# A change to a kernel

A Trainium2 kernel in raw Bass. Each change is traced through the code before it is run; then its result is given, and at the end why.

## The inputs

From the reference program:

~~~python
kernel_name = 'mk_decoder_postln_d1_seqx_r4_5c2a32'
~~~

The reference program's inputs, by name, type and shape:

~~~text
x: float32 [16, 112, 256]
ctx_2048: float32 [16, 375, 512]
mask_BxS2_if0: int32 [16, 375]
L0_attn_W_in: float32 [1024, 256]
L0_attn_conv_w: float32 [512, 4]
L0_attn_conv_b: float32 [512]
L0_attn_log_dt: float32 [512]
L0_attn_log_A_real: float32 [512, 8]
L0_attn_A_imag: float32 [512, 8]
L0_attn_C_re: float32 [512, 8]
L0_attn_C_im: float32 [512, 8]
L0_attn_D: float32 [512]
L0_attn_W_out: float32 [256, 512]
L0_xattn_W_in: float32 [256, 256]
L0_xattn_b_in: float32 [256]
L0_xattn_g_res: float32 [256]
L0_xattn_g_init: float32 [512]
L0_ffn_Wr: float32 [8, 256]
L0_ffn_br: float32 [8]
L0_ffn_W1: float32 [8, 1024, 256]
L0_ffn_b1: float32 [8, 1024]
L0_ffn_W2: float32 [8, 256, 1024]
L0_ffn_b2: float32 [8, 256]
~~~

## The kernel

This version passes the check below. Parts that the changes do not touch are left out, as marked.

~~~python
from contextlib import ExitStack
import math
import numpy as np
import concourse.bass as bass
from concourse import mybir
F32 = mybir.dt.float32
BF16 = mybir.dt.bfloat16
I32 = mybir.dt.int32
ALU = mybir.AluOpType
ACT = mybir.ActivationFunctionType
AX_X = mybir.AxisListType.X
NB, L, D = 16, 112, 256
H, MODES, TAPS = 512, 8, 4
C, PATCHES = 512, 375
NE, FF = 8, 1024
T = NB * L
P = 128
HT = H // P
DT = D // P
FT = FF // P
NC = 4
CB = NB // NC
CW = CB * L
NFFT = 2 * L
PT, PP = 3, 125
# ... lines 26 to 31 stand in the diff
DECAY = -math.log(-math.expm1(LOGP))
BCOEF = math.exp(LOGP)
MAGIC = 1.5 * 2.0 ** 23
TWO_PI_BELOW = 6.283185
PAST = 1.0e4
def constant_columns():
    t = np.arange(L)
    parts = {}
    def put(name, a):
        full = np.zeros((P, a.shape[1]), np.float32)
        full[:a.shape[0]] = a
        parts[name] = full
    put("ident", np.eye(P))
    put("iota", np.tile(np.arange(P), (P, 1)))
    put("part", np.arange(P)[:, None])
    lags = list(LO * np.arange(LA)) + list(range(LO)) + [0.5]
    put("lags", np.tile(np.array(lags), (P, 1)))
# ... lines 49 to 51 left out
    put("low_reset", np.tile((np.arange(LO) > 0).astype(float), (P, NB)))
    put("eps", np.tile(np.array([EPS, EPS_R]), (P, 1)))
# ... lines 54 to 56 left out
    zero0 = (t > 0).astype(float)
    put("f_re", cos)
    f_im = -sin
    f_im[:, 0] = nyquist
    put("f_im", f_im)
    put("f_im0", -sin * zero0)
    f_d = cos.copy()
    f_d[:, 0] = nyquist
    put("f_d", f_d)
    g_re = 2 * cos / NFFT
    g_re[0] = 1.0 / NFFT
    put("g_re", g_re)
    g_im = -2 * sin / NFFT
    g_im[0] = nyquist / NFFT
    put("g_im", g_im)
# ... lines 72 to 81 stand in the diff
        at[name] = (n, n + a.shape[1])
        n += a.shape[1]
    return at, np.concatenate(list(parts.values()), axis=1)
def need(engine, semaphore, value):
    if not (isinstance(value, int) and value <= 0):
        engine.wait_ge(semaphore, value)
def decoder_layer(nc, ins, out):
    at, _ = constant_columns()
    n_const = max(b for _, b in at.values())
    NLAG = LA + LO + 1
    with ExitStack() as ctx:
        def sb(name, shape, dt=F32):
            return ctx.enter_context(nc.sbuf_tensor(name, shape, dt))
        def sem(name):
            return ctx.enter_context(nc.semaphore(name))
        x2_rows = nc.dram_tensor("x2_rows", (T + 1, D), F32, kind="Internal").ap()
        ps = ctx.enter_context(nc.psum_tensor("ps", [P, 8, 512], F32))
        class Region:
            def __init__(self, tensor, words):
                self.tensor, self.words, self.used = tensor, words, 0
            def cut(self, words, rows=P):
                self.used += words
                assert self.used <= self.words, (self.used, self.words)
                return self.tensor[0:rows, self.used - words:self.used]
        consts = sb("consts", [P, n_const])
        n_early = at["eps"][1]
        def const(name, rows=P):
            a, b = at[name]
            return consts[0:rows, a:b]
        ident = const("ident")
        ones16 = sb("ones16", [P, P], BF16)
        tri16 = sb("tri16", [L, L], BF16)
        iota16 = sb("iota16", [L, P], BF16)
# ... lines 115 to 120 left out
        logits = sb("logits", [L, NB * NE])
# ... lines 122 to 143 left out
        hits_at = r.used
        r.cut(5 * PATCHES)
        k_prods.append(w1_flat[:, hits_at:hits_at + n_prod])
        lens = w1_flat[0:NB, hits_at:hits_at + PATCHES].bitcast(I32)
        ends = w1_flat[0:NB, hits_at + PATCHES:hits_at + 5 * PATCHES].rearrange("b (s n) -> b s n", s=4)
        assert hits_at >= 3 * DT * FF
        ends_t = r.cut(PT * NB, PP)
        pad_row = r.cut(D, 1)
        assert r.used >= 3 * DT * FF
        z_late = NE * DT * FF - 2 * CB * HT * L
        assert r.used <= z_late
        fall = k_prods[3][0:L, 0:T]
        dt_count, recip_count, mag_count = [], [], []
# ... lines 157 to 162 stand in the diff
        w_out = r.cut(HT * D).rearrange("p (k d) -> p k d", k=HT)
        spec = r.cut(3 * H, L).rearrange("p (s h) -> p s h", s=3)
        shared = sb("shared", [P, 2048])
        plug = shared[0:L, 0:T]
        decay = shared[0:L + 1, 0:T]
        b2 = shared[:, :].rearrange("p (e d) -> p e d", e=NE)
        N_B = 14544
        stage_b = sb("stage_b", [P, N_B])
        r = Region(stage_b, N_B)
        def two(words, rows=P):
            return r.cut(2 * words, rows).rearrange("p (r n) -> p r n", r=2)
        z_parts = [r.cut(2 * CB * HT * L), w1_flat[:, z_late:NE * DT * FF]]
        conv_acc = r.cut(2 * CW).rearrange("p (r n) -> p r n", r=2)
# ... lines 176 to 183 stand in the diff
        x1_pre, x1_r = two(D, L), two(D, L)
        x1_t, x2_t = two(DT * L), two(DT * L)
        u = two(D, L + 1)
# ... lines 187 to 189 left out
        q = Region(stage_b[:, late:late + 1848], 1848)
# ... lines 191 to 200 left out
        cs = small_b[0:L, 36:38]
        cs_eps = small_b[0:L, 38:40]
        rr = [small_b[:, 60 + 2 * n:62 + 2 * n] for n in range(2)]
# ... lines 204 to 230 stand in the diff
        loaded = {k: sem("loaded_" + k) for k in (
            "consts_early", "consts", "ssm", "w_in_x", "w_in_z", "conv", "w_out", "lens", "small", "b2", "w1", "w2", "pad")}
        hid_loaded = [sem(f"hid_loaded{c}") for c in range(NC)]
        digit_step, pick_set, at_ps, mark_set, at_set = (
            sem(s) for s in ("digit_step", "pick_set", "at_ps", "mark_set", "at_set"))
        ones_set, tri_set = sem("ones_set"), sem("tri_set")
        b_step, ends_ps, ends_sb, hits_set, count_ps = (
            sem(s) for s in ("b_step", "ends_ps", "ends_sb", "hits_set", "count_ps"))
        plug_set, fall_step, decay_set, decay_kept = (
            sem(s) for s in ("plug_set", "fall_step", "decay_set", "decay_kept"))
        k_exp, k_pool, k_phase, k_recip, k_sin, k_prod_set, k_sum = (
            sem(s) for s in ("k_exp", "k_pool", "k_phase", "k_recip", "k_sin", "k_prod_set", "k_sum"))
        kern_ps, kern_sb, spec_ps, spec_set = (sem(s) for s in ("kern_ps", "kern_sb", "spec_ps", "spec_set"))
        in_ps, acc_set, tap_set, conv_done, act_x, xt_ps, xt_set = (
            sem(s) for s in ("in_ps", "acc_set", "tap_set", "conv_done", "act_x", "xt_ps", "xt_set"))
        dft_ps, prod_set, y_set, z_ps, z_set, idft_ps, gate_set, out_ps = (
            sem(s) for s in ("dft_ps", "prod_set", "y_set", "z_ps", "z_set", "idft_ps", "gate_set", "out_ps"))
        x_loaded = [sem(f"x_loaded{q}") for q in range(2)]
        c_loaded = [sem(f"c_loaded{q}") for q in range(2)]
        pre_set, bn1_set, mv1_set, nr1_step, r1_set, x1r_set, x1_set = (
            sem(s) for s in ("pre_set", "bn1_set", "mv1_set", "nr1_step", "r1_set", "x1r_set", "x1_set"))
        sq_set, cs_step, cs_set, u_set, one_set = (
            sem(s) for s in ("sq_set", "cs_step", "cs_set", "u_set", "one_set"))
        gains_set = sem("gains_set")
        x1t_ps, x1t_set, cross_ps, sum2_set = (
            sem(s) for s in ("x1t_ps", "x1t_set", "cross_ps", "sum2_set"))
        bn2_set, mv2_set, nr2_step, r2_set, x2_set = (
            sem(s) for s in ("bn2_set", "mv2_set", "nr2_step", "r2_set", "x2_set"))
# ... lines 259 to 266 stand in the diff
        rows_out = [sem(f"rows_out{q}") for q in range(4)]
        rt_ps, rt_set, w1_now_set, ht_ps, ht_set, f_ps = (
            sem(s) for s in ("rt_ps", "rt_set", "w1_now_set", "ht_ps", "ht_set", "f_ps"))
        fb_set, fs_set, fbn_set, fmv_set, fn_step, fr_set, y_done = (
            sem(s) for s in ("fb_set", "fs_set", "fbn_set", "fmv_set", "fn_step", "fr_set", "y_done"))
        index_set, g_index_set = sem("index_set"), sem("g_index_set")
# ... lines 273 to 284 left out
        def f_steps(engine, step, finish=None):
# ... lines 286 to 291 left out
            used = engine.value_load(tile_expert[0:1, TILES:TILES + 1], min_val=TPE, max_val=TILES)
# ... lines 293 to 318 left out
                need(engine, s, v)
        K_PHASE = 4
        UNITS = HT * NC
# ... lines 322 to 327 stand in the diff
        @block.sync
        def _(sp):
            sp.dma_start(lens, ins["lens"]).then_inc(loaded["lens"], 16)
            sp.dma_start(consts[:, 0:n_early], ins["consts"][:, 0:n_early]).then_inc(loaded["consts_early"], 16)
            sp.dma_start(w_in[:, :, 0:H], ins["w_in"][:, :, 0:H]).then_inc(loaded["w_in_x"], 16)
            def load_hid(c):
                sp.dma_start(hid_t[:, :, c * CW:(c + 1) * CW], ins["x_t"][:, :, c * CW:(c + 1) * CW])\
                  .then_inc(hid_loaded[c], 16)
            load_hid(0)
            for dst, name in ((conv_w, "conv_w"), (conv_b, "conv_b"), (d_skip, "d_skip")):
                sp.dma_start(dst, ins[name]).then_inc(loaded["conv"], 16)
            sp.dma_start(w_in[:, :, H:2 * H], ins["w_in"][:, :, H:2 * H]).then_inc(loaded["w_in_z"], 16)
            for c in range(1, NC):
                load_hid(c)
            sp.dma_start(consts[:, n_early:], ins["consts"][:, n_early:]).then_inc(loaded["consts"], 16)
            sp.dma_start(w_out, ins["w_out"]).then_inc(loaded["w_out"], 16)
            for dst, name in ((w_x[:, :, :], "w_x"), (g_res[:, :], "g_res"), (w_r[:, :, :], "w_r"),
# ... lines 345 to 347 left out
                sp.dma_start(dst, ins[name]).then_inc(loaded["small"], 16)
            sp.dma_start(b_r[:, :], ins["b_r"].to_broadcast([L, NE])).then_inc(loaded["small"], 16)
            sp.dma_start(g_init[:, :], ins["g_init"].to_broadcast([L, D])).then_inc(loaded["small"], 16)
            sp.wait_ge(pad_set, 1)
            sp.dma_start(x2_rows[T:T + 1, :], pad_row).then_inc(loaded["pad"], 16)
# ... lines 353 to 356 left out
            def step(pair, q):
                b, par, half = seq(pair, q, 4)
                if b is not None:
                    sp.wait_ge(x2_set, b + 1)
                    sp.dma_start(x2_rows[bass.ds(b * L, L), :], x2[:, par, :]).then_inc(x2_stored[par], 16)
                b, par, half = seq(pair, q, 1)
                if b is not None:
                    sp.wait_ge(dft_ps, b + 1)
# ... lines 365 to 371 left out
                need(sp, u_set, b - 1)
                need(sp, sq_set, b - 1)
                sp.dma_start(ctx_sb[:, par, :], ins["ctx"][b, :, :]).then_inc(c_loaded[par], 16)
                need(sp, pre_set, b - 1)
                sp.dma_start(x_res[:, par, :], ins["x"][b, :, :]).then_inc(x_loaded[par], 16)
                if isinstance(b, int) and b == 0:
                    sp.wait_ge(spec_set, HT)
                    sp.wait_ge(xt_ps, HT * NC)
                    sp.wait_ge(loaded["pad"], 16)
                if b >= PRO:
                    sp.wait_ge(decay_set, 1)
                if b <= 12:
                    load_w1(b, 10 if b == 12 else 0)
            b_steps(sp, step)
            sp.wait_ge(out_ps, NB)
# ... lines 387 to 395 stand in the diff
            g = nc.gpsimd
            g.memset(ones16[:, :], 1.0).then_inc(ones_set, 1)
            g.memset(pad_row, 0.0).then_inc(pad_set, 1)
            g.memset(small_b, 1.0).then_inc(one_set, 1)
            pool.wait_ge(loaded["consts_early"], 16)
            g.tensor_copy(pick, ident[0:LA, 0:LA].unsqueeze(2).to_broadcast([LA, LA, L])).then_inc(pick_set, 1)
            g.tensor_scalar(below, const("iota", LA)[:, 0:LA].unsqueeze(2).to_broadcast([LA, LA, L]),
                            const("part", LA), None, ALU.is_gt).then_inc(pick_set, 1)
            done = 0
            def link(ins_):
                nonlocal done
                done += 1
                ins_.then_inc(k_pool, 1)
                pool.wait_ge(k_pool, done)
            def mul(o, a, b):
                link(g.tensor_tensor(o, a, b, ALU.mult))
            def add(o, a, b):
# ... lines 413 to 485 left out
            for h in range(HT):
                if h == HT - 1:
                    pool.wait_ge(ends_sb, 1)
                g.tensor_tensor(k_prods[h].rearrange("p (a c m) -> p a c m", a=LA, c=LO),
                                modes_c[:, h].unsqueeze(1).to_broadcast([P, LA, LO, 2 * MODES]),
                                modes_a[:, h].unsqueeze(2).to_broadcast([P, LA, LO, 2 * MODES]), ALU.mult)\
                 .then_inc(k_prod_set, 1)
            m_half = const("m_half", L)
            pool.wait_ge(loaded["consts"], 16)
            g.tensor_copy(tri16[:, :], const("earlier", L)).then_inc(tri_set, 1)
            g.tensor_copy(iota16[:, :], const("iota", L)).then_inc(tri_set, 1)
            pool.wait_ge(loaded["small"], 16 * 9)
            for k in range(DT):
                g.tensor_scalar(w_x[:, k, :], w_x[:, k, :], g_res[:, k:k + 1], (1 + EPS) ** -0.5, ALU.mult, ALU.mult)\
# ... lines 500 to 506 stand in the diff
                    need(pool, decay_kept, b - 3)
                    g.tensor_tensor(cs_eps, cs, const("eps", L)[:, 0:1].to_broadcast([L, 2]), ALU.add).then_inc(cs_step, 1)
                    pool.wait_ge(cs_step, half + 1)
                    g.tensor_tensor(rr[half % 2][0:L, :], cs_eps, m_half.to_broadcast([L, 2]), ALU.pow).then_inc(cs_set, 1)
                b, par, half = seq(pair, q, 0)
                if b is not None:
                    pool.wait_ge(prod_set, b + 1)
                    need(pool, idft_ps, b)
                    g.tensor_tensor(y_spec[:, 0, :], prod[:, 0, :], prod[:, 1, :], ALU.subtract)
                    g.tensor_tensor(y_spec[:, 1, :], prod[:, 2, :], prod[:, 3, :], ALU.add).then_inc(y_set, 1)
                b, par, half = seq(pair, q, 2)
                if b is not None:
# ... lines 519 to 521 left out
                    g.tensor_tensor(ve[par][:, 0:2], var.to_broadcast([L, 2]), const("eps", L), ALU.add).then_inc(nr1_step, 1)
                    pool.wait_ge(nr1_step, 2 * b + 1)
                    g.tensor_tensor(n_[:, 0:2], ve[par][:, 0:2], m_half.to_broadcast([L, 2]), ALU.pow).then_inc(nr1_step, 1)
                    apart(pool, (nr1_step, 2 * b + 2))
                    g.tensor_scalar(n_[:, 2:4], n_[:, 0:2], mean, -1.0, ALU.mult, ALU.mult).then_inc(r1_set, 1)
                b, par, half = seq(pair, q, 3)
                if b is not None:
                    mean, var, n_ = mv[1][par][:, 0:1], mv[1][par][:, 1:2], nr[1][par]
                    pool.wait_ge(mv2_set, b + 1)
                    need(pool, x2_set, b - 1)
                    g.tensor_tensor(ve[par][:, 2:3], var, const("eps", L)[:, 0:1], ALU.add).then_inc(nr2_step, 1)
                    pool.wait_ge(nr2_step, 2 * b + 1)
# ... lines 534 to 539 stand in the diff
                            const("seq_first_mT", L).unsqueeze(2).to_broadcast([L, NB, TILES]), ALU.mult)\
             .then_inc(parts_set, 1)
            m_half_f = const("m_half")
            last_token = pool.to_reg(T - 1)
            def take_index(i, place):
                g.tensor_copy(g_index[:, place, :], token_of[:, bass.ds(i, 1)]).then_inc(g_index_set, 1)
            def gather(place, index):
                g.indirect_dma_start(rows[:, place, :], None, x2_rows, bass.IndirectOffsetOnAxis(
                    ap=index, axis=0)).then_inc(rows_loaded[place], 16)
            pool.wait_ge(token_set, 1)
            pool.wait_ge(loaded["pad"], 16)
            for i in range(F_AHEAD):
                gather(i, token_of[:, i:i + 1])
            def f_step(group, q, tiles=TILES):
# ... lines 554 to 584 left out
        def _(act):
# ... lines 586 to 722 left out
            def f_step(group, q, tiles=TILES):
# ... lines 724 to 728 left out
                if i is not None:
# ... lines 730 to 732 left out
                    for m in range(FT):
                        last = a.activation(h_t[:, par, m * P:(m + 1) * P],
# ... lines 735 to 743 left out
            a.activation(token_parts[:, :, 1, :], in_tile, ACT.Copy, scale=const("part", L)).then_inc(parts_set, 1)
# ... lines 745 to 748 left out
        def _(dve):
# ... lines 750 to 781 left out
            def a_step(c, h):
# ... lines 783 to 787 left out
                for back in range(1, TAPS):
                    tap = TAPS - 1 - back
                    ins_ = v.scalar_tensor_tensor(acc[:, :, back:L], raw[:, :, 0:L - back],
# ... lines 791 to 795 left out
                    else:
                        ins_.then_inc(conv_done, 1)
# ... lines 798 to 803 left out
            for h in range(HT):
# ... lines 805 to 808 left out
                v.tensor_tensor(kern[:, h, 0:1], kern[:, h, 0:1], d_skip[:, h:h + 1], ALU.add).then_inc(k_sum, 1)
            dve.wait_ge(ends_sb, 1)
            hi, lo = digits[:, 0, :], digits[:, 1, :]
            v.tensor_scalar(hi, ends_t, 1 / LO, 0.5 / LO - 0.5, ALU.mult, ALU.add).then_inc(digit_step, 1)
            dve.wait_ge(digit_step, 1)
            v.tensor_scalar(hi, hi, MAGIC, MAGIC, ALU.add, ALU.subtract).then_inc(digit_step, 1)
            dve.wait_ge(digit_step, 2)
            v.scalar_tensor_tensor(lo, hi, -float(LO), ends_t, ALU.mult, ALU.add).then_inc(digit_step, 1)
            dve.wait_ge(digit_step, 3)
            n_ends = PT * NB
            for o, digit, base in ((hit_hi[:, :, 0:LA], hi, LA), (hit_lo, lo, LO)):
                v.tensor_tensor(o, const("iota", PP)[:, 0:base].unsqueeze(1).to_broadcast([PP, n_ends, base]),
                                digit.unsqueeze(2).to_broadcast([PP, n_ends, base]), ALU.is_equal)\
                 .then_inc(hits_set, 1)
# ... lines 823 to 829 stand in the diff
                    dve.wait_ge(spec_set, HT)
                    need(dve, y_set, b)
# ... lines 832 to 837 stand in the diff
                    dve.wait_ge(mark_set, 1)
                    v.tensor_tensor_scan(ends_at, const("low_reset", LA), marks, 0.0, ALU.mult, ALU.add).then_inc(at_set, 1)
                b, par, half = seq(pair, q, 2)
                if b is not None:
                    dve.wait_ge(c_loaded[par], 16 * (half + 1))
                    dve.wait_ge(gains_set, DT + 1)
                    need(dve, cross_ps, b - 1)
                    v.tensor_tensor(u[0:L, par, :], ctx_sb[:, par, 0:D], g_init[:, :], ALU.mult).then_inc(u_set, 1)
                b, par, half = seq(pair, q, 1)
                if b is not None:
                    dve.wait_ge(idft_ps, b + 1)
                    dve.wait_ge(z_set, HT * (b // CB + 1))
                    need(dve, out_ps, b - 1)
                    v.tensor_tensor(gated[:, par, :], ps[:, 3, 0:HT * L], z_chunk(b // CB)[:, b % CB].rearrange("p h t -> p (h t)"), ALU.mult)\
                     .then_inc(gate_set, 1)
                b, par, half = seq(pair, q, 2)
                if b is not None:
# ... lines 855 to 857 left out
                    v.tensor_tensor(x1_pre[:, par, :], ps[0:L, 4, 0:D], x_res[:, par, :], ALU.add).then_inc(pre_set, 1)
# ... lines 859 to 863 left out
                if b is not None:
# ... lines 865 to 868 left out
                    v.tensor_tensor(s2, ps[0:L, 6, 0:D], x1[:, par, :], ALU.add).then_inc(sum2_set, 1)
# ... lines 870 to 872 left out
                    v.bn_aggr(mv[1][par], bn[1]).then_inc(mv2_set, 1)
                b, par, half = seq(pair, q, 4)
                if b is not None:
# ... lines 876 to 881 stand in the diff
                    v.scalar_tensor_tensor(plug, plug, const("part", L), fall, ALU.is_ge, ALU.mult)\
                     .then_inc(decay_set, 1)
            b_steps(dve, step)
            done = 0
            def link(ins_):
                nonlocal done
# ... lines 888 to 947 stand in the diff
            dve.wait_ge(loaded["b2"], 16)
            dve.wait_ge(loaded["w1"], 16 * NB)
            def take_w1(i, place):
                e = dve.value_load(tile_expert[0:1, bass.ds(i, 1)], min_val=0, max_val=NE - 1)
                need(dve, ht_ps, i - 1)
                v.tensor_copy(w1_now[place % 2], w1[:, e, :, :]).then_inc(w1_now_set, 1)
            take_w1(0, 0)
            def f_step(group, q, tiles=TILES):
# ... lines 956 to 983 left out
        def _(pe):
# ... lines 985 to 987 left out
            for k in range(PT):
                last = m.transpose(ps[0:PP, 6, k * NB:(k + 1) * NB], ends[:, 2, k * PP:(k + 1) * PP],
                                   ident[0:NB, 0:NB])
            last.then_inc(ends_ps, 1)
            def a_in(c, h):
                unit = HT * c + h
                need(pe, conv_done, unit - HT + 1)
                for k in range(DT):
                    last_ = m.matmul(ps[:, h, 0:CW], w_in[:, k, h * P:(h + 1) * P],
                                     hid_t[:, k, bass.ds(c * CW, CW)], start=(k == 0), stop=(k == DT - 1))
                last_.then_inc(in_ps, 1)
            def a_turn(unit, h):
                pe.wait_ge(act_x, unit + 1)
                need(pe, xt_set, unit - 1)
                for b in range(CB):
                    last_ = m.transpose(ps[0:L, 4 + h % 2, b * P:(b + 1) * P],
# ... lines 1004 to 1012 left out
            def a_gate(unit):
                need(pe, z_set, unit - 1)
                for k in range(DT):
                    last_ = m.matmul(ps[:, z_bank(unit), 0:CW], w_in[:, k, H + unit % HT * P:H + (unit % HT + 1) * P],
# ... lines 1017 to 1019 left out
            def marks_of():
                pe.wait_ge(hits_set, 2)
                for b in range(NB):
                    for k in range(PT):
                        last_ = m.matmul(ps[0:LA, 4, b * LO:(b + 1) * LO], hit_hi[:, k * NB + b, 0:LA],
# ... lines 1025 to 1027 left out
            def counts(pair):
# ... lines 1029 to 1031 left out
                for n in range(2 * pair, min(2 * pair + 2, LA)):
                    o = ps[0:L, count_bank(n), n % 2 * NB * LO:(n % 2 + 1) * NB * LO]
                    last_ = m.matmul(o, pick[:, n, :], ends_at, start=True, stop=(n == 0))
                    if n > 0:
                        last_ = m.matmul(o.rearrange("p (b c) -> p b c", b=NB), below[:, n, :], full, start=False,
# ... lines 1037 to 1061 left out
            def kernel_spectrum(h):
# ... lines 1063 to 1065 left out
                for s, name in enumerate(("f_re", "f_im0", "f_d")):
                    last = m.matmul(ps[0:L, 1 + s, tile], const(name, L), kern_t[:, tile], start=True, stop=True)
                last.then_inc(spec_ps, 1)
# ... lines 1069 to 1079 left out
            transform(0, 0)
            a_gate(9)
            marks_of()
# ... lines 1083 to 1088 stand in the diff
                if (pair, q) == (0, 1):
                    a_gate(11)
                    a_gate(12)
# ... lines 1092 to 1100 left out
                if b is not None:
                    pe.wait_ge(y_set, b + 1)
                    need(pe, gate_set, b)
                    for h in range(HT):
                        for s, name in enumerate(("g_re", "g_im")):
                            last_ = m.matmul(ps[:, 3, h * L:(h + 1) * L], y_spec[:, s, h * P:(h + 1) * P],
                                             const(name, L), start=(s == 0), stop=(s == 1))
                    last_.then_inc(idft_ps, 1)
                b, par, half = seq(pair, q, 3)
                if b is not None:
                    pe.wait_ge(x1r_set, b + 1)
                    need(pe, x1t_set, b)
                    for k in range(DT):
                        last_ = m.transpose(ps[:, 5, k * L:(k + 1) * L], x1_r[:, par, k * P:(k + 1) * P],
                                            ident[0:L, 0:L])
                    last_.then_inc(x1t_ps, 1)
                b, par, half = seq(pair, q, 2)
                if b is not None:
                    pe.wait_ge(gate_set, b + 1)
                    if b == 0:
                        pe.wait_ge(plug_set, LA)
                    need(pe, pre_set, b)
                    for h in range(HT):
# ... lines 1124 to 1129 stand in the diff
                    need(pe, x2t_set, b)
                    need(pe, logit_set, b)
                    for k in range(DT):
                        last_ = m.transpose(ps[:, 7, k * L:(k + 1) * L], x2[:, par, k * P:(k + 1) * P],
                                            ident[0:L, 0:L])
                    last_.then_inc(x2t_ps, 1)
                b, par, half = seq(pair, q, 3)
                if b is not None:
                    pe.wait_ge(x1t_set, b + 1)
                    pe.wait_ge(gains_set, DT + 1)
                    pe.wait_ge(z_set, UNITS)
                    need(pe, sum2_set, b)
                    for k in range(DT):
                        m.matmul(ps[0:L, 6, 0:D], x1_t[:, par, k * L:(k + 1) * L], w_x[:, k, :],
# ... lines 1144 to 1146 left out
                    m.matmul(ps[0:L, 6, 0:D], decay_b[:, par, :], u[:, par, :], start=False, stop=True)\
                     .then_inc(cross_ps, 1)
                b, par, half = seq(pair, q, 4)
                if b is not None:
                    pe.wait_ge(x2t_set, b + 1)
                    for k in range(DT):
                        last_ = m.matmul(ps[0:L, 7, 256:256 + NE], x2_t[:, par, k * L:(k + 1) * L], w_r[:, k, :],
# ... lines 1154 to 1170 stand in the diff
                need(pe, rt_set, i)
                for k in range(DT):
                    last_ = m.transpose(ps[:, 6, k * P:(k + 1) * P], rows[:, place, k * P:(k + 1) * P], ident)
                last_.then_inc(rt_ps, 1)
            def f_step(group, q, tiles=TILES):
                i, place, gr = tile_of(group, q, 0, tiles)
                if i is not None:
# ... lines 1178 to 1181 left out
                    for f in range(FT):
                        for k in range(DT):
                            last_ = m.matmul(ps[:, 2 * par + f // 4, (f % 4) * P:(f % 4 + 1) * P],
                                             w1_now[par][:, k, f * P:(f + 1) * P], rows_t[:, par, k * P:(k + 1) * P],
                                             start=(k == 0), stop=(k == DT - 1))
                    last_.then_inc(ht_ps, 1)
# ... lines 1188 to 1191 left out
                if i is not None:
# ... lines 1193 to 1198 left out
                    for f in range(FT):
                        last_ = m.matmul(ps[:, 4 + par, 0:D], h_t[:, par, f * P:(f + 1) * P], w2[:, e, f, :],
# ... lines 1201 to 1250 left out
~~~

## The check

Each version is built for the chip and then run in the instruction-level simulator with its race detector on. The run must end, and the outputs must be finite and agree with the reference within bounds. A version can fail by a data race, a semaphore race, a deadlock, NaN or inf, wrong values, a read of memory that it has not written, or a refusal by the build. The simulator fills memory that was never written with NaN and refuses most reads of bytes that still belong to an earlier tile.

## Change 1, to the kernel above

~~~diff
--- before.py
+++ after.py
@@ -26,6 +26,7 @@
 LO, LA = 16, L // 16
 TILES = (T - NE) // P + NE
 TPE = -(-T // P)
+GROUPS = ((0, 4), (4, 4), (8, 2), (10, 4), (14, 2))
 EPS = 1e-5
 EPS_R = EPS * EPS / (1 + EPS)
 LOGP = -0.001
@@ -72,10 +73,6 @@
     put("earlier", (t[:, None] < t[None, :]).astype(float))
     put("seq_first_mT", np.tile(np.arange(NB) * L - T, (P, 1)))
     put("expert_m8", np.tile(np.arange(NE) - NE, (P, NB)))
-    not_first = np.ones((NE, NB))
-    not_first[:, 0] = 0
-    put("seq_reset", np.tile(not_first.ravel(), (P, 1)))
-    put("tile_from", np.tile(P * np.arange(TPE), (P, NE)))
     put("tile_no", np.tile(np.arange(TILES).repeat(NE), (P, 1)))
     at, n = {}, 0
     for name, a in parts.items():
@@ -157,6 +154,8 @@
         w2_flat = sb("w2", [P, NE * FT * D])
         w2 = w2_flat[:, :].rearrange("p (e m d) -> p e m d", e=NE, m=FT)
         r = Region(w2_flat, NE * FT * D)
+        place_at = (NE // 2 + 2) * FT * D
+        in_place = w2_flat[0:L, place_at:place_at + NB * P // 2].bitcast(BF16).rearrange("p (b n) -> p b n", b=NB)
         x_time = r.cut(NB * H, L).rearrange("p (b h) -> p b h", b=NB)
         hid_t = r.cut(DT * T).rearrange("p (k t) -> p k t", k=DT)
         w_in = r.cut(DT * 2 * H).rearrange("p (k h) -> p k h", k=DT)
@@ -176,8 +175,16 @@
         def z_chunk(c):
             return z_parts[c // 2][:, c % 2 * CB * HT * L:(c % 2 + 1) * CB * HT * L]\
                 .rearrange("p (b h t) -> p b h t", b=CB, h=HT)
+        q = Region(stage_b[:, 2 * DT * FF:r.used], r.used - 2 * DT * FF)
+        one_hot = q.cut(NB * NE // 2, L).bitcast(BF16)
+        counted = q.cut(len(GROUPS) * NE // 2, L).bitcast(BF16).rearrange("p (g e) -> p g e", e=NE)
+        key, ranked = q.cut(CB * NE, L), q.cut(CB * NE, L)
+        best, first = q.cut(CB, L), q.cut(CB, L)
+        tile_in, part_in = q.cut(NB, L), q.cut(NB, L)
+        ones8 = q.cut(NE)
         prod = r.cut(4 * H, L).rearrange("p (s h) -> p s h", s=4)
         y_spec = r.cut(2 * H, L).rearrange("p (s h) -> p s h", s=2)
+        after_spec = r.used
         gated = two(HT * L)
         x_res, x1, x2_sum, x2, ctx_sb = two(D, L), two(D, L), two(D, L), two(D, L), two(C, L)
         late = r.used
@@ -204,27 +211,21 @@
         ve = [small_b[0:L, 46 + 4 * q:49 + 4 * q] for q in range(2)]
         r = Region(stage_b, N_B)
         h_t = two(FF)
+        w1_now_at = [after_spec, r.used]
+        r = Region(stage_b[:, after_spec:], N_B - after_spec)
+        r.cut(DT * FF)
+        w1_now = [stage_b[:, at:at + DT * FF].rearrange("p (k f) -> p k f", k=DT) for at in w1_now_at]
         rows_t = two(D)
         y_sum, y_row = two(D), two(D)
         rows = r.cut(4 * D).rearrange("p (r n) -> p r n", r=4)
-        w1_now_at = [r.used]
-        r.cut(DT * FF)
-        w1_now_at.append(r.used)
-        rt = r.cut(9 * NB * NE).rearrange("p (s n) -> p s n", s=9)
-        one_hot = r.cut(NB * NE // 2, L).bitcast(BF16)
-        in_place = r.cut(NB * P // 2, L).bitcast(BF16).rearrange("p (b n) -> p b n", b=NB)
-        assert r.used - w1_now_at[1] >= DT * FF
-        w1_now = [stage_b[:, at:at + DT * FF].rearrange("p (k f) -> p k f", k=DT) for at in w1_now_at]
-        tile_n = r.cut(NE * TPE)
         per_e = r.cut(4 * NE).rearrange("p (s e) -> p s e", s=4)
         tile_hits = r.cut(TILES * NE)
         tile_e = r.cut(2 * (TILES + 1)).rearrange("p (s n) -> p s n", s=2)
         tile_expert = r.cut(TILES + 1).bitcast(I32)
-        slot_f = r.cut(NB, L)
-        slot_part, slot_tile = r.cut(NB, L), r.cut(NB, L)
+        from_tile, slot_tile = r.cut(NB * NE, L), r.cut(NB, L)
         in_tile = r.cut(NB * TILES, L).rearrange("p (b i) -> p b i", b=NB)
         token_parts = r.cut(NB * TILES, L).bitcast(BF16).rearrange("p (b s i) -> p b s i", b=NB, s=2)
-        token_of = r.cut(TILES).bitcast(I32)
+        token_f, token_of = r.cut(TILES), r.cut(TILES).bitcast(I32)
         f_bn, f_mv, f_nr = r.cut(6), two(2), two(2)
         f_index = two(1).bitcast(I32)
         g_index = r.cut(4).bitcast(I32).rearrange("p (r n) -> p r n", r=4)
@@ -259,8 +260,8 @@
         x2_stored = [sem(f"x2_stored{q}") for q in range(2)]
         x2t_ps, x2t_set, logit_ps, logit_set = (
             sem(s) for s in ("x2t_ps", "x2t_set", "logit_ps", "logit_set"))
-        r_step, one_hot_set, rank_ps, experts_set, pad_set = (
-            sem(s) for s in ("r_step", "one_hot_set", "rank_ps", "experts_set", "pad_set"))
+        r_step, one_hot_set, rank_ps, experts_set, pad_set, rank_step, counted_step = (
+            sem(s) for s in ("r_step", "one_hot_set", "rank_ps", "experts_set", "pad_set", "rank_step", "counted_step"))
         place_set, in_tile_set, parts_set, token_ps, token_set = (
             sem(s) for s in ("place_set", "in_tile_set", "parts_set", "token_ps", "token_set"))
         rows_loaded = [sem(f"rows_loaded{q}") for q in range(4)]
@@ -322,6 +323,10 @@
         Z_EARLY, Z_TAIL = 2, 9
         def count_bank(n):
             return 5 - n // 2 % 2
+        def rank_of(g):
+            return ps[0:L, 2, 64 * (g % 2):64 * (g % 2) + GROUPS[g][1] * NE]
+        total_ps = ps[:, 2, 128:128 + NE]
+        token_at = ps[:, 2, 256:256 + 2 * TILES]
         def z_bank(unit):
             return 6 + unit % 2
         block = ctx.enter_context(nc.Block())
@@ -387,9 +392,9 @@
             sp.wait_ge(gate_set, NB)
             sp.wait_ge(cross_ps, NB)
             sp.dma_start(shared[:, :], ins["b2"].to_broadcast([P, NE * D])).then_inc(loaded["b2"], 16)
-            for e in range(NE // 2, NE):
-                if e == NE - 1:
-                    sp.wait_ge(rows_loaded[0], 16)
+            for e in (4, 5, 7, 6):
+                if e == 6:
+                    sp.wait_ge(token_ps, 1)
                 sp.dma_start(w2[:, e, :, :], ins["w2"][:, e, :, :]).then_inc(loaded["w2"], 16)
         @block.gpsimd
         def _(pool):
@@ -500,7 +505,10 @@
                  .then_inc(gains_set, 1)
             g.tensor_scalar(g_init[:, :], g_init[:, :], BCOEF, 0.0, ALU.mult, ALU.add).then_inc(gains_set, 1)
             pool.wait_ge(one_set, 1)
+            g_ = g
             def step(pair, q):
+                if 2 * pair + q in (9, 13, 15, 19):
+                    count_group((9, 13, 15, 19).index(2 * pair + q))
                 b, par, half = seq(pair, q, 1)
                 if b is not None and par == 1:
                     pool.wait_ge(sq_set, b + 1)
@@ -534,6 +542,17 @@
                     g.tensor_tensor(n_[:, 0:1], ve[par][:, 2:3], m_half, ALU.pow).then_inc(nr2_step, 1)
                     apart(pool, (nr2_step, 2 * b + 2))
                     g.tensor_scalar(n_[:, 1:2], n_[:, 0:1], mean, -1.0, ALU.mult, ALU.mult).then_inc(r2_set, 1)
+            counted_at = 0
+            def count_group(g):
+                nonlocal counted_at
+                b0, n = GROUPS[g]
+                pool.wait_ge(one_hot_set, g + 1)
+                for b in range(b0, b0 + n):
+                    need(pool, counted_step, counted_at)
+                    last = g_.tensor_tensor(counted[:, g + 1, :], counted[:, g + (b > b0), :],
+                                            one_hot[:, b * NE:(b + 1) * NE], ALU.add)
+                    last.then_inc(counted_step, 1)
+                    counted_at += 1
             b_steps(pool, step)
             pool.wait_ge(in_tile_set, 1)
             g.tensor_tensor(token_parts[:, :, 0, :], in_tile,
@@ -823,7 +842,43 @@
             dve.wait_ge(loaded["consts"], 16)
             def normalize(o, src, m, rs):
                 return v.tensor_scalar(o, src, m, rs, ALU.subtract, ALU.mult)
+            ranked_at = 0
+            def then_next(ins_):
+                nonlocal ranked_at
+                ranked_at += 1
+                ins_.then_inc(rank_step, 1)
+                dve.wait_ge(rank_step, ranked_at)
+            def rank_token(g):
+                b0, n = GROUPS[g]
+                be = lambda x: x.rearrange("p (b e) -> p b e", e=NE)
+                lg, k_, m8 = be(logits[:, b0 * NE:(b0 + n) * NE]), be(key[:, 0:n * NE]), be(const("expert_m8", L)[:, 0:n * NE])
+                dve.wait_ge(logit_set, b0 + n)
+                if g == 0:
+                    then_next(v.memset(ones8, 1.0))
+                    then_next(v.memset(counted[:, 0, :], 0.0))
+                then_next(v.tensor_reduce(best[:, 0:n], lg, AX_X, ALU.max))
+                then_next(v.tensor_tensor(k_, lg, best[:, 0:n].unsqueeze(2).to_broadcast([L, n, NE]), ALU.is_equal))
+                then_next(v.tensor_tensor(k_, k_, m8, ALU.mult))
+                then_next(v.tensor_reduce(first[:, 0:n], k_, AX_X, ALU.min))
+                v.tensor_tensor(be(one_hot[:, b0 * NE:(b0 + n) * NE]), m8,
+                                first[:, 0:n].unsqueeze(2).to_broadcast([L, n, NE]), ALU.is_equal).then_inc(one_hot_set, 1)
+            def find_slot(g):
+                b0, n = GROUPS[g]
+                be = lambda x: x.rearrange("p (b e) -> p b e", e=NE)
+                t_, p_ = tile_in[:, b0:b0 + n], part_in[:, b0:b0 + n]
+                dve.wait_ge(rank_ps, g + 1)
+                then_next(v.tensor_tensor(ranked[:, 0:n * NE], rank_of(g), one_hot[:, b0 * NE:(b0 + n) * NE], ALU.mult))
+                then_next(v.tensor_reduce(p_, be(ranked[:, 0:n * NE]), AX_X, ALU.add))
+                then_next(v.tensor_scalar(t_, p_, 1 / P, 0.5 / P - 0.5, ALU.mult, ALU.add))
+                then_next(v.tensor_scalar(t_, t_, MAGIC, MAGIC, ALU.add, ALU.subtract))
+                then_next(v.scalar_tensor_tensor(p_, t_, -float(P), p_, ALU.mult, ALU.add))
+                for b in range(b0, b0 + n):
+                    v.tensor_scalar(in_place[:, b, :], iota16[:, :], part_in[:, b:b + 1], None, ALU.is_equal)\
+                     .then_inc(place_set, 1)
+            dve.wait_ge(tri_set, 2)
             def step(pair, q):
+                if 2 * pair + q == 18:
+                    rank_token(3)
                 b, par, half = seq(pair, q, 0)
                 if b is not None:
                     dve.wait_ge(dft_ps, b + 1)
@@ -832,6 +887,8 @@
                     for n, (x_part, k_part) in enumerate(((0, 0), (1, 1), (0, 1), (1, 2))):
                         last = v.tensor_tensor(prod[:, n, :], ps[0:L, x_part, :], spec[:, k_part, :], ALU.mult)
                     last.then_inc(prod_set, 1)
+                if 2 * pair + q == 14:
+                    rank_token(2)
                 if (pair, q) == (0, 0):
                     dve.wait_ge(at_ps, 1)
                     v.tensor_scalar(marks, ps[0:LA, 4, 0:NB * LO], 1.0, None, ALU.min).then_inc(mark_set, 1)
@@ -876,6 +933,12 @@
                     dve.wait_ge(logit_ps, b + 1)
                     v.tensor_tensor(logits[:, bass.ds(b * NE, NE)], ps[0:L, 7, 256:256 + NE], b_r[:, :],
                                     ALU.add).then_inc(logit_set, 1)
+                if 2 * pair + q in (8, 12):
+                    rank_token((2 * pair + q - 8) // 4)
+                if 2 * pair + q in (9, 13):
+                    find_slot((2 * pair + q - 9) // 4)
+                if 2 * pair + q in (14, 18):
+                    find_slot((2 * pair + q - 6) // 4)
                 if (pair, q) == (1, 0):
                     dve.wait_ge(fall_step, 2)
                     dve.wait_ge(plug_set, LA)
@@ -888,60 +951,31 @@
                 done += 1
                 ins_.then_inc(r_step, 1)
                 dve.wait_ge(r_step, done)
-            dve.wait_ge(logit_set, NB)
+            rank_token(len(GROUPS) - 1)
+            find_slot(len(GROUPS) - 1)
             dve.wait_ge(x2t_set, NB)
             for q in range(2):
                 dve.wait_ge(x2_stored[q], 16 * NB // 2)
-            be = lambda x, n=L: x[0:n].rearrange("p (b e) -> p b e", b=NB)
-            lg = logits[:, :].rearrange("p (b e) -> p b e", b=NB)
-            best, key, first = rt[0:L, 0, 0:NB], rt[0:L, 1, :], rt[0:L, 2, 0:NB]
-            m8 = const("expert_m8", L)
-            link(v.tensor_reduce(best, lg, AX_X, ALU.max))
-            link(v.tensor_tensor(be(key), lg, best.unsqueeze(2).to_broadcast([L, NB, NE]), ALU.is_equal))
-            link(v.tensor_tensor(key, key, m8, ALU.mult))
-            link(v.tensor_reduce(first, be(key), AX_X, ALU.min))
-            link(v.tensor_tensor(be(rt[0:L, 3, :]), be(m8), first.unsqueeze(2).to_broadcast([L, NB, NE]),
-                                 ALU.is_equal))
-            chosen = rt[0:L, 3, :]
-            v.tensor_copy(one_hot, chosen).then_inc(one_hot_set, 1)
-            dve.wait_ge(rank_ps, 1)
-            tot, run_, excl = rt[:, 4, :], rt[:, 5, :], rt[:, 6, :]
-            link(v.tensor_copy(tot.rearrange("p (e b) -> p b e", b=NB),
-                               ps[:, 1, 0:NB * NE].rearrange("p (b e) -> p b e", b=NB)))
-            link(v.tensor_tensor_scan(run_, const("seq_reset"), tot, 0.0, ALU.mult, ALU.add))
-            link(v.tensor_tensor(excl, run_, tot, ALU.subtract))
-            count = run_.rearrange("p (e b) -> p e b", b=NB)[:, :, NB - 1:NB]
-            tn = tile_n.rearrange("p (e j) -> p e j", e=NE)
-            link(v.tensor_tensor(tn, count.to_broadcast([P, NE, TPE]),
-                                 const("tile_from").rearrange("p (e j) -> p e j", e=NE), ALU.is_gt))
-            link(v.tensor_reduce(per_e[:, 0, :], tn, AX_X, ALU.add))
-            link(v.memset(per_e[:, 1, :], 1.0))
-            link(v.tensor_tensor_scan(per_e[:, 2, :], per_e[:, 1, :], per_e[:, 0, :], 0.0, ALU.mult, ALU.add))
-            link(v.tensor_tensor(per_e[:, 3, :], per_e[:, 2, :], per_e[:, 0, :], ALU.subtract))
-            link(v.scalar_tensor_tensor(
-                rt[0:L, 7, :].rearrange("p (b e) -> p e b", b=NB),
-                per_e[0:L, 3, :].unsqueeze(2).to_broadcast([L, NE, NB]), float(P),
-                excl[0:L].rearrange("p (e b) -> p e b", b=NB), ALU.mult, ALU.add))
-            link(v.tensor_tensor(rt[0:L, 7, :], rt[0:L, 7, :], ps[0:L, 0, 0:NB * NE], ALU.add))
-            link(v.tensor_tensor(rt[0:L, 7, :], rt[0:L, 7, :], chosen, ALU.mult))
-            link(v.tensor_reduce(slot_f, be(rt[:, 7, :]), AX_X, ALU.add))
-            link(v.tensor_scalar(slot_tile, slot_f, 1 / P, 0.5 / P - 0.5, ALU.mult, ALU.add))
-            link(v.tensor_scalar(slot_tile, slot_tile, MAGIC, MAGIC, ALU.add, ALU.subtract))
+            tiles_of, run_, from_ = per_e[:, 0, :], per_e[:, 1, :], per_e[:, 2, :]
+            link(v.tensor_scalar(tiles_of, total_ps, 1 / P, (P - 1) / P + 0.5 / P - 0.5, ALU.mult, ALU.add))
+            link(v.tensor_scalar(tiles_of, tiles_of, MAGIC, MAGIC, ALU.add, ALU.subtract))
+            link(v.tensor_tensor_scan(run_, ones8, tiles_of, 0.0, ALU.mult, ALU.add))
+            link(v.tensor_tensor(from_, run_, tiles_of, ALU.subtract))
+            be = lambda x: x.rearrange("p (b e) -> p b e", e=NE)
+            link(v.tensor_tensor(be(from_tile), be(one_hot), from_[0:L].unsqueeze(1).to_broadcast([L, NB, NE]), ALU.mult))
+            link(v.tensor_reduce(slot_tile, be(from_tile), AX_X, ALU.add))
+            link(v.tensor_tensor(slot_tile, slot_tile, tile_in, ALU.add))
             v.tensor_tensor(in_tile, slot_tile.unsqueeze(2).to_broadcast([L, NB, TILES]),
                             const("iota", L)[:, 0:TILES].unsqueeze(1).to_broadcast([L, NB, TILES]), ALU.is_equal)\
              .then_inc(in_tile_set, 1)
-            link(v.scalar_tensor_tensor(slot_part, slot_tile, -float(P), slot_f, ALU.mult, ALU.add))
-            dve.wait_ge(tri_set, 2)
-            for b in range(NB):
-                v.tensor_scalar(in_place[:, b, :], iota16[:, :], slot_part[:, b:b + 1], None, ALU.is_equal)\
-                 .then_inc(place_set, 1)
             dve.wait_ge(token_ps, 1)
-            v.tensor_scalar(token_of, ps[:, 2, 0:TILES], float(T), None, ALU.add).then_inc(token_set, 1)
+            link(v.tensor_reduce(token_f, token_at.rearrange("p (s i) -> p i s", s=2), AX_X, ALU.add))
+            v.tensor_scalar(token_of, token_f, float(T), None, ALU.add).then_inc(token_set, 1)
             link(v.tensor_tensor(tile_hits.rearrange("p (i e) -> p i e", e=NE),
                                  const("tile_no").rearrange("p (i e) -> p i e", e=NE),
-                                 per_e[:, 2, :].unsqueeze(1).to_broadcast([P, TILES, NE]), ALU.is_ge))
+                                 run_.unsqueeze(1).to_broadcast([P, TILES, NE]), ALU.is_ge))
             link(v.tensor_reduce(tile_e[:, 0, 0:TILES], tile_hits.rearrange("p (i e) -> p i e", e=NE), AX_X, ALU.add))
-            v.tensor_copy(tile_e[:, 1, TILES:TILES + 1], per_e[:, 2, NE - 1:NE])
+            v.tensor_copy(tile_e[:, 1, TILES:TILES + 1], run_[:, NE - 1:NE])
             link(v.tensor_scalar(tile_e[:, 1, 0:TILES], tile_e[:, 0, 0:TILES], float(NE - 1), None, ALU.min))
             v.tensor_copy(tile_expert, tile_e[:, 1, :]).then_inc(experts_set, 1)
             dve.wait_ge(experts_set, 1)
@@ -1083,6 +1117,23 @@
             a_gate(10)
             pe.wait_ge(loaded["w_out"], 16)
             pe.wait_ge(loaded["small"], 16 * 9)
+            def rank_group(g):
+                b0, n = GROUPS[g]
+                pe.wait_ge(ones_set, 1)
+                pe.wait_ge(tri_set, 2)
+                pe.wait_ge(one_hot_set, g + 1)
+                need(pe, counted_step, b0)
+                hot = lambda b: one_hot[:, b * NE:(b + 1) * NE]
+                o = rank_of(g).rearrange("p (b e) -> p b e", e=NE)
+                m.matmul(rank_of(g), tri16[:, :], one_hot[:, b0 * NE:(b0 + n) * NE], start=True, stop=False)
+                last_ = m.matmul(o, ones16[0:L, 0:L], counted[:, g, :].unsqueeze(1).to_broadcast([L, n, NE]),
+                                 start=False, stop=False)
+                for i in range(n - 1):
+                    last_ = m.matmul(o[:, i + 1:n, :], ones16[0:L, 0:L],
+                                     hot(b0 + i).unsqueeze(1).to_broadcast([L, n - 1 - i, NE]),
+                                     start=False, stop=(i == n - 2))
+                if g < len(GROUPS) - 1:
+                    last_.then_inc(rank_ps, 1)
             def step(pair, q):
                 if (pair, q) != (0, 0):
                     transform(pair, q)
@@ -1124,6 +1175,10 @@
                         last_ = m.matmul(ps[0:L, 4, 0:D], gated[:, par, h * L:(h + 1) * L], w_out[:, h, :],
                                          start=(h == 0), stop=(h == HT - 1))
                     last_.then_inc(out_ps, 1)
+                if 2 * pair + q in (9, 13):
+                    rank_group((2 * pair + q - 9) // 4)
+                if 2 * pair + q in (14, 18):
+                    rank_group((2 * pair + q - 6) // 4)
                 b, par, half = seq(pair, q, 4)
                 if b is not None:
                     pe.wait_ge(x2_set, b + 1)
@@ -1154,17 +1209,18 @@
                                          start=(k == 0), stop=(k == DT - 1))
                     last_.then_inc(logit_ps, 1)
             b_steps(pe, step)
-            pe.wait_ge(ones_set, 1)
-            pe.wait_ge(one_hot_set, 1)
-            pe.wait_ge(tri_set, 2)
-            m.matmul(ps[0:L, 0, 0:NB * NE], tri16[:, :], one_hot, start=True, stop=True)
-            m.matmul(ps[:, 1, 0:NB * NE], ones16[0:L, :], one_hot, start=True, stop=True).then_inc(rank_ps, 1)
+            rank_group(len(GROUPS) - 1)
+            b0, n = GROUPS[-1]
+            m.matmul(total_ps, ones16[0:L, :], counted[:, len(GROUPS) - 1, :], start=True, stop=False)
+            for b in range(b0, b0 + n):
+                last = m.matmul(total_ps, ones16[0:L, :], one_hot[:, b * NE:(b + 1) * NE], start=False,
+                                stop=(b == NB - 1))
+            last.then_inc(rank_ps, 1)
             pe.wait_ge(parts_set, 2)
             for b in range(NB):
                 pe.wait_ge(place_set, b + 1)
-                for part in range(2):
-                    last = m.matmul(ps[:, 2, 0:TILES], in_place[:, b, :], token_parts[:, b, part, :],
-                                    start=(b == 0 and part == 0), stop=(b == NB - 1 and part == 1))
+                last = m.matmul(token_at, in_place[:, b, :], token_parts[:, b].rearrange("p s i -> p (s i)"),
+                                start=(b == 0), stop=(b == NB - 1))
             last.then_inc(token_ps, 1)
             def turn_rows(i, place, gr):
                 pe.wait_ge(rows_loaded[place], 16 * (gr + 1))
~~~

### Trace

1. Hunks in order:
- `GROUPS` covers 16 sequences as 4+4+2+4+2. Constants `seq_reset` and `tile_from` go.
- `in_place` moves into `w2_flat`.
- A new Region `q` at `stage_b` word 4096 holds `one_hot`, `counted`, `key`, `ranked`, `best`, `first`, `tile_in`, `part_in`, `ones8`.
- The late layout is rebuilt from `after_spec`.
- Semaphores `rank_step` and `counted_step` are new.
- `rank_of`, `total_ps` and `token_at` all use PSUM bank 2.
- SP loads w2 experts in order 4, 5, 7, 6, the last gated on `token_ps`.
- Pool gains `count_group`; DVE gains `rank_token`/`find_slot` and a shorter tail; PE gains `rank_group`, a total, and a 42-column token matmul.

2. Region `q`. `z_parts[0]` is 3584 words and `conv_acc` 896, so `r.used` = 4480 and `q` has 384 words. Its cuts are 64+20+32+32+4+4+16+16+8 = 196. `counted` has 5×8 bf16 and index `g + 1` reaches 4, so it fits. The bytes belonged to `conv_acc`; `prod` starts at 4480, so phase B leaves them alone. First write is at slot 8, after PE waited `z_set, UNITS` and `act_x`, and DVE has since waited on PE. `h_t` takes 0..2048 and `w1_now[1]` 2048..4096, ending exactly where `q` begins.

3. Late layout. `after_spec` = 4480+2048+1024 = 7552. Cuts after it: 2048 (`w1_now[0]`), 512, 1024, 1024, 32, 168, 44, 22, 144, 336, 336, 42, then 20 for the small ones: 5752, ending at 13304 of 14544. Do these overlay live phase B buffers? `per_e` (12160) lies on `x1_r`, and `token_parts` (12906..13242) on `x1_t`/`x2_t`. Their PE readers raise `x1t_ps`, `cross_ps` and `logit_ps`; DVE writes the tail only after `logit_set` 16, `x2t_set, NB` and all of `x2_stored`. `w1_now[0]` covers `gated`, `x_res`, `x1` and part of `x2_sum`, whose last uses precede those same waits. Pool's gather into `rows` follows `token_set`. Closed.

4. `in_place`. `place_at` = 6·8·256 = 12288, 1024 words, the front of expert 6. Beneath it lies `w_in` (11776..13824). Could an `a_gate` still read `w_in` when `find_slot(0)` writes at slot 9? Its `dve.wait_ge(rank_ps, g + 1)` is met by PE after stage 3 of b=0, where `pe.wait_ge(z_set, UNITS)` requires all 16 gates finished. Expert 6's DMA waits `token_ps` 1, set by the last reader. Expert 5 ends at 12288. Expert 7 (14336..16384) covers `w_out` and `spec`; SP waits `out_ps, NB` and `gate_set, NB` first, so losing the `rows_loaded[0]` wait exposes nothing there.

5. Slots, taking `seq` as b = slot − lag, which its uses suggest although the definition is left out. Logits of b land at slot b+4.
- `rank_token(0)` at slot 8 needs logits 0..3 (slot 7).
- `rank_token(1)` at 12 needs 8 (slot 11).
- `rank_token(2)` at 14 needs 10 (slot 13).
- `rank_token(3)` at 18 needs 14 (slot 17).
- The last group runs after the loop.

All are DVE's own earlier increments.

6. Is there a cycle? PE `rank_group(0)` at 9 waits `one_hot_set` 1, from DVE slot 8; `rank_group(1)` at 13 waits 2 and `counted_step` 4, from Pool slot 9. `rank_group(2)` at 14 waits 3, issued by DVE in slot 14 after its stage 0, which needs only `dft_ps` from PE's transform at the head of slot 14. It also needs `counted_step` 8, from Pool slot 13. `rank_group(3)` at 18 needs 10 (Pool 15); group 4 needs 14 (Pool 19). Pool slot 9 blocks at its start on DVE slot 8, which uses Pool results through slot 8 only. SP's `token_ps` wait comes after every load DVE needs in the tail, `b2` included. No cycle.

7. `rank_ps`. Groups 0..3 raise it once each; group 4 raises nothing and the total raises the fifth. `find_slot(4)` waits 5, so both rank and total are complete, TensorE finishing matmuls in program order. `counted_step` has one writer, and Pool waits `counted_at` before each dependent add. The first add skips that wait, but `one_hot_set` 1 follows the `then_next` memset of `counted[:, 0, :]`.

8. Bank 2. Could PE write while DVE reads `rank_of(g)`? The Trainium skill's PSUM page makes any overlap in one bank and quadrant an error, even at other columns. `rank_group(1)` waits `one_hot_set` 2, issued after `find_slot(0)`; group 2 after `find_slot(1)`; group 3 after `find_slot(2)`; group 4 after `find_slot(3)`. Token matmuls wait `parts_set` 2, downstream of `in_tile_set`, which DVE issues after linked reads of `total_ps`. Each `start=True` clears bits in the whole bank, as that page states, but no other group is open there. Printed phase B matmuls use banks 0, 1 and 3 to 7; the spectrum's bank 2 use ended before `spec_set, HT`. The expert matmul's bank 2 use follows `token_set`, thus the token read.

9. Rank arithmetic. tri gives earlier tokens of the same sequence, `counted[g]` earlier groups, and the loop adds sequence b0+i to sequences i+1..n−1. For n=4 the counts are 3, 2, 1 blocks; for n=2 there is one, with `stop` true. `counted` holds at most 16 per partition, exact in bf16.

10. Slots and tiles. floor(p/128) is computed per token; base tile is added later through `from_tile`, equal to the old slot because bases are whole tiles. Ceiling: count 0 gives 0.496, rounding to 0; count 1 gives 1.504−1+… which is misstated; the value is 1/128+127/128+1/256−1/2 = 0.504, rounding to 1. Count 128 gives 1.496, rounding to 1. Good.

11. Token sum. 42 columns hold both parts; `"p (s i) -> p i s"` reduces s, and adding T leaves the pad row T for empty places. 112(b−16) is exact in bf16. Each DVE instruction reads at most one PSUM tensor, Pool reads only SBUF, and fp32 pointer scalars feed `is_equal`.

12. DVE neighbours. `then_next` waits on each dependent result; `first`'s final reader is ordered by `one_hot_set` → PE → `rank_ps` before its next write. `iota16` is covered by the early `tri_set` 2, which Pool reaches without any DVE step of `b_steps`.

13. No fault was found. The riskiest access is `in_place` over `w_in` mid-phase, closed by `rank_ps` after `pe.wait_ge(z_set, UNITS)`. Left-out lines (`seq`, w2 consumers) remain the residual risk. The forecast is a pass.

Verdict before the run: it passes the check (chance of passing: 80 in 100).

### Result

The version passed the check. It also gave the right result on a Trainium2 chip.

## Why change 1 passed

A near version failed with a data race:

~~~text
RaceCondition: Single-core race (core 0)
WRITE(stage_b) without proper synchronization with prior op READ(stage_b) which is Activation instruction #55, but this WRITE is only synchronized with Activation instructions through #51.
Prior Instruction I-1254 : ACT Activation wait:S[xt_ps]>=14 out=[dt.float32@w1_set+10112:[[16384, 128], [1, 448]]] in=[dt.float32@stage_b_set+4032:[[14544, 128], [1, 448]], dt.float32@w1_set+9663:[[16384, 128], [1, 1]], 1, 0] func=ActivationFunctionType.Silu  update:S[act_x]++1
Current Instruction I-2814 : DVE Memset wait:S[tri_set]>=2 out=[dt.float32@stage_b_set+4284:[[14544, 128], [1, 8]]] mode=Const constant=1065353216  update:S[rank_step]++1
~~~

From that version to this one:

~~~diff
--- before.py
+++ after.py
@@ -854,4 +854,7 @@
                 lg, k_, m8 = be(logits[:, b0 * NE:(b0 + n) * NE]), be(key[:, 0:n * NE]), be(const("expert_m8", L)[:, 0:n * NE])
                 dve.wait_ge(logit_set, b0 + n)
+                if g == 0:
+                    then_next(v.memset(ones8, 1.0))
+                    then_next(v.memset(counted[:, 0, :], 0.0))
                 then_next(v.tensor_reduce(best[:, 0:n], lg, AX_X, ALU.max))
                 then_next(v.tensor_tensor(k_, lg, best[:, 0:n].unsqueeze(2).to_broadcast([L, n, NE]), ALU.is_equal))
@@ -874,7 +877,4 @@
                      .then_inc(place_set, 1)
             dve.wait_ge(tri_set, 2)
-            v.memset(ones8, 1.0).then_inc(rank_step, 1)
-            v.memset(counted[:, 0, :], 0.0).then_inc(rank_step, 1)
-            ranked_at += 2
             def step(pair, q):
                 if 2 * pair + q == 18:
~~~

The weakest place is the scratch laid over `conv_acc`. `conv_acc` fills words 3584 to 4480 of `stage_b`. The new region starts at 4096, so `ones8` lands at 4096+188 = 4284, the address in the message.

In the near version both memsets stood just before `step` was defined, behind `dve.wait_ge(tri_set, 2)`. That wait says nothing about ScalarE's last reads. The message names Silu I-1254 (Activation #55) reading 448 words from 4032, up to 4480, while memset I-2814 is ordered only through Activation #51.

Here the memsets sit in `rank_token` under `if g == 0:`, called at step 8. The wait there, `dve.wait_ge(logit_set, b0 + n)`, counts DVE's own increments; ordering comes from earlier steps. One chain, printed in part, is I-1254's `act_x` increment, `pe.wait_ge(act_x, unit + 1)`, `xt_ps`, `sp.wait_ge(xt_ps, HT * NC)`, then later context loads, which DVE awaits by `dve.wait_ge(c_loaded[par], 16 * (half + 1))`. `dve.wait_ge(logit_ps, b + 1)` likely gives another. The call sites of `a_turn`, its increment of `xt_ps` and the definition of `seq` are left out.

The rule, that a write over reused bytes must be ordered after the old reader, comes from the message. The `counted` memset, at 4160, lies in the same range; the message does not report a race on it.

The trace in hindsight. Step 2 decided it: the first write into the region is at slot 8, after the `act_x` readers. Step 13 instead called `in_place` the riskiest access, though the near failure was at `ones8`.

Step 6 is false in "needs only `dft_ps`": DVE's stage 0 also waits `spec_set` and `need(dve, y_set, b)`. The latter is met by Pool's earlier steps, so there is still no cycle.

Step 10's "1.504−1+…" is wrong; its own correction, 0.504, is right.

Step 5 guessed `seq`. Step 8's banks 0 and 1, and the end of the spectrum's use of bank 2, rest on left-out lines, as does step 12's "without any DVE step". The result settles those doubts for this run in the simulator, and separately the values on the chip.

To carry over. When scratch for a later phase is laid over an earlier phase's buffer, check its first write, initial memsets included, against the last reader on every engine. A wait on an unrelated semaphore such as `tri_set` does not order it.
